# A change to a kernel

A Trainium2 kernel in Tile. Each change is traced through the code before it is run; then its result is given, and at the end why.

## The reference

~~~python
import numpy as np
import jax
import jax.numpy as jnp
def _softmax(x, axis=-1):
    return jax.nn.softmax(x, axis=axis)
def _gelu(x):
    return jax.nn.gelu(x, approximate=True)
def _silu(x):
    return jax.nn.silu(x)
def _sigmoid(x):
    return jax.nn.sigmoid(x)
def _layernorm(x, axis=-1, eps=1e-05):
    m = jnp.mean(x, axis=axis, keepdims=True)
    v = jnp.var(x, axis=axis, keepdims=True)
    return (x - m) / jnp.sqrt(v + eps)
def _scatter_add(tgt, idx, src, axis=0):
    return tgt.at[idx].add(src)
def _segment_sum(src, seg, n):
    return jax.ops.segment_sum(src, seg, n)
kernel_name = 'mk_macaron_d1_jaxref_r8_032874'
def setup_inputs(seed: int=0):
    np.random.seed(seed)
    _w = jnp.asarray
    def _L0_attn_setup():
        import jax, jax.numpy as jnp
        import numpy as np
        BATCH, SEQ, D_MODEL, N_HEADS, D_HEAD = (2, 256, 256, 16, 128)
        ATTN_SCALE = np.sqrt(D_HEAD).astype(np.float32)
        IGNORE = jnp.float32(-100000.0)
        key = jax.random.key(seed)
        ks = jax.random.split(key, 5)
        init = 1.0 / np.sqrt(D_MODEL)
        return {'x': jax.random.normal(ks[0], (BATCH, SEQ, D_MODEL), jnp.float32), 'W_Q': jax.random.normal(ks[1], (N_HEADS, D_MODEL, D_HEAD), jnp.float32) * init, 'W_K': jax.random.normal(ks[2], (N_HEADS, D_MODEL, D_HEAD), jnp.float32) * init, 'W_V': jax.random.normal(ks[3], (N_HEADS, D_MODEL, D_HEAD), jnp.float32) * init, 'W_O': jax.random.normal(ks[4], (N_HEADS, D_HEAD, D_MODEL), jnp.float32) * init, 'b_Q': jnp.zeros((N_HEADS, D_HEAD), jnp.float32), 'b_K': jnp.zeros((N_HEADS, D_HEAD), jnp.float32), 'b_V': jnp.zeros((N_HEADS, D_HEAD), jnp.float32), 'b_O': jnp.zeros((D_MODEL,), jnp.float32)}
    _L0_attn_in = _L0_attn_setup()
    def _L0_ffn_setup():
        import jax, jax.numpy as jnp
        import numpy as np
        H = 256
        E = 8
        TOP_K = 2
        I_MOE = 176
        I_SH = 704
        BS, NT = (2, 64)
        key = jax.random.key(seed)
        ks = jax.random.split(key, 7)
        s = lambda d: (1.0 / np.sqrt(d)).astype(np.float32)
        return {'hidden_states': jax.random.normal(ks[0], (BS, NT, H), jnp.float32), 'gate_w': jax.random.normal(ks[1], (E, H), jnp.float32) * s(H), 'w1': jax.random.normal(ks[2], (E, 2 * I_MOE, H), jnp.float32) * s(H), 'w2': jax.random.normal(ks[3], (E, H, I_MOE), jnp.float32) * s(I_MOE), 'shared_gate_up_w': jax.random.normal(ks[4], (2 * I_SH, H), jnp.float32) * s(H), 'shared_down_w': jax.random.normal(ks[5], (H, I_SH), jnp.float32) * s(I_SH), 'shared_gate_w': jax.random.normal(ks[6], (1, H), jnp.float32) * s(H)}
    _L0_ffn_in = _L0_ffn_setup()
    _d = {'L0_attn_x': _L0_attn_in['x'], 'L0_attn_W_Q': _L0_attn_in['W_Q'], 'L0_attn_W_K': _L0_attn_in['W_K'], 'L0_attn_W_V': _L0_attn_in['W_V'], 'L0_attn_W_O': _L0_attn_in['W_O'], 'L0_attn_b_Q': _L0_attn_in['b_Q'], 'L0_attn_b_K': _L0_attn_in['b_K'], 'L0_attn_b_V': _L0_attn_in['b_V'], 'L0_attn_b_O': _L0_attn_in['b_O'], 'L0_ffn_gate_w': _L0_ffn_in['gate_w'], 'L0_ffn_w1': _L0_ffn_in['w1'], 'L0_ffn_w2': _L0_ffn_in['w2'], 'L0_ffn_shared_gate_up_w': _L0_ffn_in['shared_gate_up_w'], 'L0_ffn_shared_down_w': _L0_ffn_in['shared_down_w'], 'L0_ffn_shared_gate_w': _L0_ffn_in['shared_gate_w']}
    _x0 = _d['L0_attn_x']
    _d['L0_attn_x'] = jax.random.normal(jax.random.fold_in(jax.random.key(seed), 1), (4, 256, 256), dtype=_x0.dtype)
    del _x0
    return _d
def reference(L0_attn_x, L0_attn_W_Q, L0_attn_W_K, L0_attn_W_V, L0_attn_W_O, L0_attn_b_Q, L0_attn_b_K, L0_attn_b_V, L0_attn_b_O, L0_ffn_gate_w, L0_ffn_w1, L0_ffn_w2, L0_ffn_shared_gate_up_w, L0_ffn_shared_down_w, L0_ffn_shared_gate_w):
    def _L0_attn_ref(x, W_Q, W_K, W_V, W_O, b_Q, b_K, b_V, b_O):
        import jax, jax.numpy as jnp
        import numpy as np
        BATCH, SEQ, D_MODEL, N_HEADS, D_HEAD = (2, 256, 256, 16, 128)
        ATTN_SCALE = np.sqrt(D_HEAD).astype(np.float32)
        IGNORE = jnp.float32(-100000.0)
        q = jnp.einsum('bpd,hde->bphe', x, W_Q) + b_Q
        k = jnp.einsum('bpd,hde->bphe', x, W_K) + b_K
        v = jnp.einsum('bpd,hde->bphe', x, W_V) + b_V
        scores = jnp.einsum('bqhe,bkhe->bhqk', q, k) / ATTN_SCALE
        S = x.shape[1]
        causal = jnp.tril(jnp.ones((S, S), bool))
        scores = jnp.where(causal, scores, IGNORE)
        attn = jax.nn.softmax(scores, axis=-1)
        z = jnp.einsum('bkhe,bhqk->bqhe', v, attn)
        out = jnp.einsum('bqhe,hed->bqd', z, W_O) + b_O
        return out
    def _L0_ffn_ref(hidden_states, gate_w, w1, w2, shared_gate_up_w, shared_down_w, shared_gate_w):
        import jax, jax.numpy as jnp
        import numpy as np
        H = 256
        E = 8
        TOP_K = 2
        I_MOE = 176
        I_SH = 704
        BS, NT = (2, 64)
        bs, nt, h = hidden_states.shape
        x = hidden_states.reshape(-1, h)
        T = x.shape[0]
        gu = x @ shared_gate_up_w.T
        g, u = jnp.split(gu, 2, axis=-1)
        shared = jax.nn.silu(g) * u @ shared_down_w.T
        shared = jax.nn.sigmoid(x @ shared_gate_w.T) * shared
        logits = x @ gate_w.T
        probs = jax.nn.softmax(logits.astype(jnp.float32), axis=-1)
        top_w, top_i = jax.lax.top_k(probs, TOP_K)
        top_w = top_w / jnp.sum(top_w, axis=-1, keepdims=True)
        combine = jnp.zeros((T, E), top_w.dtype).at[jnp.arange(T)[:, None], top_i].set(top_w)
        gu_e = jnp.einsum('th,eih->tei', x, w1)
        ge, ue = jnp.split(gu_e, 2, axis=-1)
        he = jax.nn.silu(ge) * ue
        ye = jnp.einsum('tei,ehi->teh', he, w2)
        out = jnp.einsum('teh,te->th', ye, combine.astype(x.dtype)) + shared
        return out.reshape(bs, nt, h)
    x = L0_attn_x
    x = x + 0.5 * _L0_ffn_ref(_layernorm(x, axis=-1), L0_ffn_gate_w, L0_ffn_w1, L0_ffn_w2, L0_ffn_shared_gate_up_w, L0_ffn_shared_down_w, L0_ffn_shared_gate_w)
    x = x + _L0_attn_ref(_layernorm(x, axis=-1), L0_attn_W_Q, L0_attn_W_K, L0_attn_W_V, L0_attn_W_O, L0_attn_b_Q, L0_attn_b_K, L0_attn_b_V, L0_attn_b_O)
    x = x + 0.5 * _L0_ffn_ref(_layernorm(x, axis=-1), L0_ffn_gate_w, L0_ffn_w1, L0_ffn_w2, L0_ffn_shared_gate_up_w, L0_ffn_shared_down_w, L0_ffn_shared_gate_w)
    return x
_drawn_inputs = setup_inputs
def setup_inputs(seed=0):
    import zlib
    import numpy as np
    out = dict(_drawn_inputs(seed))
    spreads = {'L0_attn_b_Q': (0.0, 0.1),
     'L0_attn_b_K': (0.0, 0.1),
     'L0_attn_b_V': (0.0, 0.1),
     'L0_attn_b_O': (0.0, 0.1)}
    factors = {}
    for name, (base, spread) in spreads.items():
        noise = np.random.default_rng([zlib.crc32(name.encode()), seed]).standard_normal(out[name].shape)
        drawn = base * np.exp(spread * noise) if base else spread * noise
        out[name] = jnp.asarray(drawn.astype(out[name].dtype))
    for name, factor in factors.items():
        out[name] = (out[name] * factor).astype(out[name].dtype)
    return out
~~~

## The kernel

This version passes the check below. Parts that the changes do not touch are left out, as marked.

~~~python
import math
from contextlib import ExitStack
import concourse.bass as bass
import concourse.tile as tile
from concourse import mybir
from concourse.masks import make_identity
from concourse._compat import with_exitstack
F32 = mybir.dt.float32
F32R = mybir.dt.float32r
BF16 = mybir.dt.bfloat16
I32 = mybir.dt.int32
AF = mybir.ActivationFunctionType
ALU = mybir.AluOpType
AX = mybir.AxisListType
P = 128
B, S, D = 4, 256, 256
H, DH = 16, 128
E, IM, ISH = 8, 176, 704
NT = B * S // P
TPB = 4
NB = NT // TPB
TB = TPB * P
DC = D // P
GU = 2 * IM
REST = IM - P
HALF = 64
NSC = ISH // P
GH = 2
NG = H // GH
SLOT_TILES = 2 * NT + E - 1
NEG = -1.0e30
LN_EPS = 1e-5
SCALE = 1.0 / math.sqrt(DH)
CONSTS = {
    "ident": P, "before": P, "iota": P, "mask": 3 * P, "rank": NT * E, "thr": E * NT,
    "edge": SLOT_TILES + 1, "tok": 2 * NT,
}
@with_exitstack
def tile_macaron(
    ctx: ExitStack,
    tc: tile.TileContext,
    x,
    w_route,
    w_gu,
# ... lines 45 to 57 stand in the diff
):
    nc = tc.nc
    const = ctx.enter_context(tc.tile_pool(name="const", bufs=1))
    work = ctx.enter_context(tc.tile_pool(name="work", bufs=2))
    small = ctx.enter_context(tc.tile_pool(name="small", bufs=1))
    psum = ctx.enter_context(tc.tile_pool(name="psum", bufs=2, space=bass.MemoryType.PSUM))
    dram = ctx.enter_context(tc.tile_pool(name="dram", bufs=1, space=bass.MemoryType.DRAM))
    def ps_a(name):
        return psum.tile([P, 512], F32, tag="a", name=name, bufs=4)
# ... lines 67 to 70 left out
    normed = dram.tile([B * S, D], F32, name="normed")
    results = dram.tile([SLOT_TILES * P, D], F32, name="results")
    def keep(name, shape, dtype=F32):
        return const.tile(list(shape), dtype, tag=name, name=name)
# ... lines 75 to 88 left out
    def area(name, phase, size, dtype):
        return work.tile([P, size], dtype, tag=name, name=f"{name}_{phase}", bufs=1)
    def area_a(phase):
        t = area("area_a", phase, E * DC * GU, F32R)
        if phase != 2:
            m["w1lo"] = t.rearrange("p (e i) -> p e i", e=E)
            m["w1lo_flat"] = t
            return
        m["wqk0"] = [[carve(t, (q * 2 + i) * W, [DC, GH * DH]) for i in range(2)] for q in range(2)]
        m["wo"] = [carve(t, (4 + i) * W, [GH, D]) for i in range(2)]
        m["wv"] = [carve(t, (6 + i) * W, [DC, GH * DH]) for i in range(2)]
        m["z"] = [[carve(t, 8 * W + i * TB, [TB]) for i in range(2)]]
    def area_b(phase):
        t1 = area("area_b1", phase, 6 * TB, F32R)
# ... lines 103 to 110 left out
    def area_c(phase):
        t1 = area("area_c1", phase, 2688, F32 if phase == 2 else F32R)
        t2 = area("area_c2", phase, 1536, F32)
        if phase == 2:
            m["q"] = [carve(t1, b * TB, [TB]) for b in range(2)]
            m["k"] = [carve(t1, (2 + b) * TB, [TB]) for b in range(2)]
            m["aT"].append(carve(t1, 4 * TB, [3 * P]))
            m["s"] = [carve(t2, b * 3 * P, [3, P]) for b in range(4)]
            return
        m["xgT"] = [[carve(t1, (b * 2 + i) * D, [DC, P]) for i in range(2)] for b in range(3)]
        m["hT"] = [carve(t1, 1536 + b * 384, [2, P]) for b in range(3)]
        m["hL"] = [carve(t1, 1536 + b * 384 + 256, [P]) for b in range(3)]
        m["xg"] = [carve(t2, b * D, [D]) for b in range(4)]
        m["y"] = [carve(t2, 1024 + b * D, [D]) for b in range(2)]
        J = SLOT_TILES
        m["past"] = carve(t2, 0, [2 * NT, J + 1])
# ... lines 127 to 139 stand in the diff
        at += size
    ident = part["ident"]
    mask = part["mask"].rearrange("p (b k) -> p b k", k=P)
    rank = part["rank"].rearrange("p (t e) -> p t e", e=E)
    thr = part["thr"].rearrange("p (e j) -> p e j", e=E)
    tok = part["tok"].rearrange("p (i t) -> p i t", i=2)
    def split(raw, hi, lo, lo_eng=None):
        nc.scalar.copy(hi, raw)
        (lo_eng or nc.vector).tensor_tensor(lo, raw, hi, ALU.subtract)
    def staged(name, shape, src, queue):
        t = work.tile(shape, F32, tag="stage", name=name, bufs=3)
        queue.dma_start(t, src)
        return t
    half = keep("half", [P, TPB])
    nc.gpsimd.memset(half, -0.5)
# ... lines 155 to 185 stand in the diff
    nc.gpsimd.memset(ones, 1.0)
    hid = [keep(f"hid{i}", [P, 2 * P]) for i in range(2)]
    for t in hid:
# ... lines 189 to 237 stand in the diff
            nc.sync.dma_start(
                normed[blk * TB : (blk + 1) * TB, :].rearrange("(t p) d -> p t d", p=P), t
            )
    def turn(blk, n):
        pts = [ps_b(f"lnp_{n}_{blk}_{dc}") for dc in range(DC)]
        for dc in range(DC):
            for tt in range(TPB):
                nc.tensor.transpose(
                    pts[dc][:, tt * P : (tt + 1) * P], xn[n, blk][:, tt, dc * P : (dc + 1) * P], ident
                )
            nc.scalar.copy(xT[blk][0][:, dc, :], pts[dc])
            nc.vector.tensor_tensor(xT[blk][1][:, dc, :], pts[dc], xT[blk][0][:, dc, :], ALU.subtract)
    lg = {}
    lT = {}
    def stat(n, name, shape=(P, NT), dt=F32):
        return small.tile(list(shape), dt, tag=name, name=f"{name}_{n}")
    def logits(blk, n):
        pl = ps_b(f"pl_{n}_{blk}")
        for dc in range(DC):
            passes(pl, [w[:, dc, :] for w in wr], [t[:, dc, :] for t in xT[blk]], dc == 0, dc == DC - 1)
        lT[blk] = work.tile([P, TB], F32, tag="h", name=f"lT_{n}_{blk}")
        nc.vector.tensor_copy(lT[blk][: E + 1, :], pl[: E + 1, :])
    def logits_turn(blk, n):
        if blk == 0:
            lg[n] = stat(n, "lg", (P, NT, E + 1))
        pt = ps_b(f"plt_{n}_{blk}")
        for tt in range(TPB):
            nc.tensor.transpose(
                pt[:, tt * 16 : tt * 16 + E + 1], lT[blk][: E + 1, tt * P : (tt + 1) * P],
                ident[: E + 1, : E + 1],
            )
        nc.vector.tensor_copy(
            lg[n][:, blk * TPB : (blk + 1) * TPB, :],
            pt[:, : TPB * 16].rearrange("p (t e) -> p t e", e=16)[:, :, : E + 1],
        )
    def route(n):
        lo = lg[n][:, :, :E]
        oh = stat(n, "oh", (P, 2, NT, E))
        gates = stat(n, "gates", (P, 3, NT))
        def spread(t):
            return t.unsqueeze(2).to_broadcast([P, NT, E])
        def first_max(src, k, oh_k):
            m = stat(n, f"m{k}")
            nc.vector.tensor_reduce(m, src, AX.X, ALU.max)
            eq = stat(n, "eq", (P, NT, E))
            nc.vector.tensor_tensor(eq, src, spread(m), ALU.is_equal)
            nc.vector.tensor_mul(eq, eq, rank)
            r = stat(n, "r")
            nc.vector.tensor_reduce(r, eq, AX.X, ALU.max)
            nc.vector.tensor_tensor(oh_k, eq, spread(r), ALU.is_equal)
            return m
        m1 = first_max(lo, 1, oh[:, 0])
        rest = stat(n, "rest", (P, NT, E))
        nc.vector.scalar_tensor_tensor(rest, oh[:, 0], -3.0e38, lo, ALU.mult, ALU.add)
        m2 = first_max(rest, 2, oh[:, 1])
# ... lines 293 to 298 stand in the diff
            pr[:, : (NT + 1) * E], before, both.rearrange("p t e -> p (t e)"), start=True, stop=False
        )
        for t in range(NT):
            nc.tensor.matmul(
                pr[:, (t + 1) * E : (NT + 1) * E].rearrange("p (t e) -> p t e", e=E),
                ones,
                both[:, t : t + 1, :].to_broadcast([P, NT - t, E]),
                start=False,
                stop=t == NT - 1,
# ... lines 308 to 310 left out
        more = stat(n, "more", (P, E, NT))
        nc.vector.tensor_tensor(
            more, rk[:, NT, :].unsqueeze(2).to_broadcast([P, E, NT]), thr, ALU.is_gt
# ... lines 314 to 328 left out
        slot = stat(n, "slot", (P, 2 * NT))
        nc.vector.tensor_reduce(slot, atk.rearrange("p k t e -> p (k t) e"), AX.X, ALU.add)
        J = SLOT_TILES
        past = m["past"]
        nc.vector.tensor_tensor(
            past,
            slot.unsqueeze(2).to_broadcast([P, 2 * NT, J + 1]),
            part["edge"].unsqueeze(1).to_broadcast([P, 2 * NT, J + 1]),
            ALU.is_ge,
        )
        tiles = stat(n, "tiles", (P, 2 * NT))
        nc.vector.tensor_reduce(tiles, past, AX.X, ALU.add)
        place = stat(n, "place", (P, 2 * NT))
        nc.vector.scalar_tensor_tensor(place, tiles, -float(P), slot, ALU.mult, ALU.add)
        nc.vector.tensor_scalar(place, place, float(P), None, ALU.add)
        yield gates, None, None
        nc.vector.tensor_tensor(past[:, :, :J], past[:, :, :J], past[:, :, 1:], ALU.subtract)
        here = m["here"]
        for i in range(2):
            for k in range(2):
                ts = slice(k * NT, (k + 1) * NT)
                nc.vector.tensor_tensor(
# ... lines 351 to 363 stand in the diff
        yield gates, None, None
        pi = ps_b(f"pi_{n}")
# ... lines 366 to 372 stand in the diff
            nc.vector.tensor_reduce(
                token, pi[:, : 2 * J].rearrange("p (i j) -> p j i", i=2), AX.X, ALU.add
            )
        done = stat(n, "done", (1, J, E))
        nc.vector.tensor_scalar(end[0:1], end[0:1], float(P), None, ALU.mult)
        nc.vector.tensor_tensor(
            done, end[0:1].unsqueeze(1).to_broadcast([1, J, E]),
            part["edge"][0:1, :J].unsqueeze(2).to_broadcast([1, J, E]), ALU.is_le,
        )
        ex = stat(n, "ex", (1, J))
        nc.vector.tensor_reduce(ex, done, AX.X, ALU.add)
        expert = stat(n, "expert", (1, J), I32)
# ... lines 385 to 395 stand in the diff
            out=m["xg"][j % 4],
            out_offset=None,
            in_=normed[:, :],
            in_offset=bass.IndirectOffsetOnAxis(ap=token[:, j : j + 1], axis=0),
            bounds_check=B * S - 1,
            oob_is_err=True,
        )
    def expert_a(n, j):
        pt = ps_b(f"pxg_{n}_{j}")
        for dc in range(DC):
            nc.tensor.transpose(
                pt[:, dc * P : (dc + 1) * P], m["xg"][j % 4][:, dc * P : (dc + 1) * P], ident
            )
        pt3 = pt[:, :D].rearrange("p (c t) -> p c t", c=DC)
        t = m["xgT"][j % 3]
        nc.scalar.copy(t[0], pt3)
        nc.vector.tensor_tensor(t[1], pt3, t[0], ALU.subtract)
# ... lines 413 to 418 left out
        for dc in range(DC):
# ... lines 420 to 433 left out
    def expert_c(n, j):
# ... lines 435 to 440 left out
        nc.scalar.copy(t.rearrange("p c t -> p (c t)"), ph[:, : 2 * P])
        nc.vector.tensor_tensor(m["hL"][j % 3], ph[:, :P], t[:, 0, :], ALU.subtract)
        nc.vector.tensor_tensor(t[HALF:, 1, :], ph[HALF:, P : 2 * P], t[HALF:, 1, :], ALU.subtract)
    def expert_d(n, j):
        e = chosen[j]
        py = ps_a(f"py_{n}_{j}")
        at = [bass.ds(e * (2 * D) + c * D, D) for c in range(2)]
        t = m["hT"][j % 3]
        passes(py[:, :D], (t[:, 0, :], m["hL"][j % 3]), [w[:, at[0]] for w in w2f], True, False)
        for i in range(2):
            nc.tensor.matmul(py[:, :D], t[:, 1, :], w2f[i][:, at[1]], start=False, stop=i == 1)
# ... lines 452 to 472 stand in the diff
            nc.vector.scalar_tensor_tensor(
                xx, back[t, k], gates[:, k, t : t + 1], xx, ALU.mult, ALU.add
            )
    def shared_up(blk, n):
        xs = xT[blk]
        for i, c in enumerate((NSC, *range(NSC))):
            nm = f"{n}_{blk}_{c}"
            last = c == NSC
            ps = []
            for k in range(1 if last else 2):
                p = ps_a(f"psh_{nm}_{k}")
                for dc in range(DC):
                    passes(
                        p, [w[:, 2 * c + k, dc, :] for w in wsgu], [t[:, dc, :] for t in xs],
                        dc == 0, dc == DC - 1,
                    )
                ps.append(p)
                if k == 0 and not last:
                    yield
            h = work.tile([P, TB], F32, tag="h", name=f"h_{nm}")
            hi = m["hid"][0 if last else 2 * c + 1]
            if last:
                up = slice(HALF, P)
                nc.scalar.activation(h[up], ps[0][:HALF], AF.Silu)
                nc.vector.tensor_mul(h[up], h[up], ps[0][up])
                nc.vector.tensor_copy(hi[up], h[up])
                nc.scalar.copy(hi[:HALF], hi[up])
                nc.vector.tensor_tensor(hi[up], h[up], hi[up], ALU.subtract)
            else:
                nc.scalar.activation(h, ps[0], AF.Silu)
                nc.vector.tensor_mul(h, h, ps[1])
                split(h, hi, m["hid"][2 * c + 2])
            yield
    def shared_down(blk, n, tt, gates):
        cols = slice(tt * P, (tt + 1) * P)
        po = ps_c(f"pso_{n}_{blk}_{tt}")
        for i in range(2):
            nc.tensor.matmul(
                po[:, :D], m["hid"][0][:, cols], wsdown[i][:, NSC, :], start=i == 0, stop=False
            )
        for c in range(NSC):
            passes(
                po[:, :D], [t[:, cols] for t in m["hid"][2 * c + 1 : 2 * c + 3]],
                [w[:, c, :] for w in wsdown], False, c == NSC - 1,
            )
# ... lines 518 to 542 stand in the diff
    units = [(g, blk, j) for g in range(NG) for blk in range(NB) for j in range(GH)]
    def project(i, name):
        g, blk, j = units[i]
        h = g * GH + j
        w = m[f"wqk{g % 2}"]["qk".index(name)]
        pp = ps_a(f"p{name}_{blk}_{h}")
        for dc in range(DC):
            passes(
                pp, [t[:, dc, j * DH : (j + 1) * DH] for t in w], [t[:, dc, :] for t in xT[blk]],
                dc == 0, dc == DC - 1,
            )
        if name == "q":
            nc.scalar.activation(m["q"][i % 2], pp, AF.Identity, bias=bq[:, h : h + 1])
        else:
            nc.vector.tensor_scalar(m["k"][i % 2], pp, bk[:, h : h + 1], None, ALU.add)
    def values(i, b):
        g, blk, _ = units[i]
# ... lines 560 to 571 left out
    def scores(i, b):
        o = b * S
        nm = f"{i}_{b}"
# ... lines 575 to 610 left out
        g, blk, j = units[i]
# ... lines 612 to 623 left out
    def project_out(i, b):
        g, blk, _ = units[i]
# ... lines 626 to 635 left out
    def attention_step(i, extra=()):
        extra = dict(extra)
# ... lines 638 to 655 left out
                project_out(i - 2, b)
            elif j == 1 and nxt:
                values(nxt, b)
        others(0)
        turn_scores(i, 0)
        turn_scores(i, 1)
        do(3)
        others(1)
# ... lines 664 to 711 stand in the diff
                expert_c(n, j - 1)
            if j + 2 < J:
# ... lines 714 to 830 stand in the diff
    from concourse.bass_utils import run_bass_kernel_spmd
    a = {n.removeprefix("L0_"): np.asarray(v) for n, v in inputs.items()}
    w1 = a["ffn_w1"].transpose(2, 0, 1)
    w1 = w1.reshape(DC, P, E, GU).transpose(1, 2, 0, 3)
    sgu = a["ffn_shared_gate_up_w"]
    g, u = sgu[:ISH], sgu[ISH:]
    n = NSC * P
    chunks = np.stack([g[:n].reshape(NSC, P, D), u[:n].reshape(NSC, P, D)], axis=1)
# ... lines 839 to 858 stand in the diff
    consts = {
        "ident": np.eye(P),
        "before": row[:, None] < row[None, :],
        "iota": np.tile(row, (P, 1)),
        "mask": np.concatenate([NEG * (row[:, None] < row[None, :] - o) for o in (0, P, 0)], axis=1),
        "rank": np.tile(E - np.arange(E), (P, NT)),
        "thr": np.tile(P * np.arange(NT), (P, E)),
        "edge": np.tile(P * np.arange(SLOT_TILES + 1), (P, 1)),
        "tok": np.concatenate([row[:, None].repeat(NT, axis=1), np.tile(P * np.arange(NT), (P, 1))], axis=1),
    }
    arrays["consts"] = np.concatenate([consts[n] for n in CONSTS], axis=1).astype(np.float32)
    arrays = {f"in_{n}": np.ascontiguousarray(v) for n, v in arrays.items()}
# ... lines 871 to 880 left out
~~~

## The check

Each version is built for the chip and then run in the instruction-level simulator with its race detector on. The run must end, and the outputs must be finite and agree with the reference within bounds. A version can fail by a data race, a semaphore race, a deadlock, NaN or inf, wrong values, a read of memory that it has not written, or a refusal by the build. The simulator fills memory that was never written with NaN and refuses most reads of bytes that still belong to an earlier tile. Tile gives a tile its slot at its first write; tiles of one tag take their slots in the order in which the code first writes them, while other ready work may be reordered; a deadlock over slots is found when the kernel is built. The race detector takes semaphore waits and drains, with what follows from them, as order. Queue order serves between TensorE's matmuls and transposes, except in the row-tile case below; on another engine it does not order a compute instruction's write after an earlier compute instruction's read, whatever the distance. It also counts as data races, when nothing orders them, two engines on one PSUM bank and 32-partition quadrant, reads included; two matmuls from different row tiles of one tiling mode into one bank and quadrant; and two Pool instructions in which different Q7 cores both read or both write the same 16 partitions, the cores being counted from each operand's start partition. A wait on an engine's compute instruction covers its earlier compute instructions. Most reads of SBUF or PSUM bytes last written under another tensor's name are refused, padding included.

## Change 1, to the kernel above

~~~diff
--- before.py
+++ after.py
@@ -45,13 +45,8 @@
     w_down,
     w_sgu,
     w_sdown,
-    w_q,
-    w_k,
-    w_v,
-    w_o,
-    b_q,
-    b_k,
-    b_v,
+    w_heads,
+    b_qkv,
     b_o,
     consts,
     out,
@@ -127,13 +122,10 @@
         m["here"] = carve(t2, 2 * NT * (J + 1), [2, 2 * NT, J], BF16)
         m["at"] = carve(t2, 1024, [2, NT, E])
     xt = [keep(f"x{blk}", [P, TPB, D]) for blk in range(NB)]
-    def load_x(blk):
-        for tt in range(TPB):
-            t = blk * TPB + tt
-            nc.sync.dma_start(xt[blk][:, tt, :], x[t * P : (t + 1) * P, :])
-    load_x(0)
+    def load_x(blk, t0, t1):
+        rows = slice((blk * TPB + t0) * P, (blk * TPB + t1) * P)
+        nc.sync.dma_start(xt[blk][:, t0:t1, :], x[rows, :].rearrange("(t p) d -> p t d", p=P))
     cst = keep("cst", [P, sum(CONSTS.values())])
-    nc.sync.dma_start(cst, consts)
     part, at = {}, 0
     for name, size in CONSTS.items():
         part[name] = cst[:, at : at + size]
@@ -155,31 +147,19 @@
     wr = [keep(f"wr{i}", [P, DC, P], F32R) for i in range(2)]
     for i in range(2):
         nc.gpsimd.memset(wr[i].bitcast(F32), 0.0)
-    raw = staged("wr_raw", [P, DC, E + 1], w_route, nc.scalar)
-    split(raw, wr[0][:, :, : E + 1], wr[1][:, :, : E + 1])
+    def router_weights():
+        raw = staged("wr_raw", [P, DC, E + 1], w_route, nc.sync)
+        split(raw, wr[0][:, :, : E + 1], wr[1][:, :, : E + 1])
     wsgu = [keep(f"wsgu{i}", [P, 11, DC, P], F32R) for i in range(2)]
     def sgu_weights(c):
         n = slice(c, min(c + 2, 11))
-        raw = staged(f"sgu{c}", [P, n.stop - n.start, DC, P], w_sgu[:, n], nc.scalar)
+        raw = staged(f"sgu{c}", [P, n.stop - n.start, DC, P], w_sgu[:, n], nc.sync)
         split(raw, wsgu[0][:, n], wsgu[1][:, n])
     wsdown = [keep(f"wsdown{i}", [P, NSC + 1, D], F32R) for i in range(2)]
-    nc.gpsimd.memset(wsdown[1][HALF:, NSC, :].bitcast(F32), 0.0)
     def sdown_weights(c):
-        if c < NSC:
-            n = slice(c, min(c + 2, NSC))
-            raw = staged(
-                f"sdown{c}", [P, n.stop - c, D],
-                w_sdown[n.start * P : n.stop * P, :].rearrange("(c p) d -> p c d", p=P), nc.sync,
-            )
-            split(raw, wsdown[0][:, n], wsdown[1][:, n])
-            return
-        raw = work.tile([P, D], F32, tag="stage", name="sdown_half", bufs=3)
-        for i in range(2):
-            nc.sync.dma_start(raw[i * HALF : (i + 1) * HALF, :], w_sdown[NSC * P :, :])
-        nc.scalar.copy(wsdown[0][:, NSC, :], raw)
-        nc.vector.tensor_tensor(
-            wsdown[1][:HALF, NSC, :], raw[:HALF], wsdown[0][:HALF, NSC, :], ALU.subtract
-        )
+        n = slice(c, c + 2)
+        raw = staged(f"sdown{c}", [P, 2, D], w_sdown[:, n], nc.sync)
+        split(raw, wsdown[0][:, n], wsdown[1][:, n])
     one8 = keep("one8", [P, E])
     nc.gpsimd.memset(one8, 1.0)
     ones = keep("ones", [P, P], BF16)
@@ -189,49 +169,41 @@
         nc.gpsimd.memset(t[:, P:], 0.0)
     w1hi = keep("w1hi", [P, E, DC * GU], F32R)
     w2 = [keep(f"w2{i}", [P, E, 2, D], F32R) for i in range(2)]
-    for i in range(2):
-        nc.gpsimd.memset(w2[i][:, :, 1, :].bitcast(F32), 0.0)
     before = keep("before", [P, P], BF16)
     def gu_weights(n, e, lo_eng):
         raw = staged(f"w1_{n}_{e}", [P, DC * GU], w_gu[:, e, :], nc.sync)
         if n == 1:
             nc.scalar.copy(w1hi[:, e], raw)
         lo_eng.tensor_tensor(m["w1lo"][:, e], raw, w1hi[:, e], ALU.subtract)
-    def down_weights(e):
-        es = slice(e, e + 1)
-        raw = work.tile([P, 1, 2, D], F32, tag="stage", name=f"w2_{e}", bufs=3)
-        nc.sync.dma_start(raw[:, :, 0, :], w_down[es, :P, :].rearrange("e p d -> p e d"))
-        for i in range(2):
-            nc.sync.dma_start(
-                raw[i * HALF : i * HALF + REST, :, 1, :],
-                w_down[es, P:, :].rearrange("e p d -> p e d"),
-            )
-        split(raw[:, :, 0, :], w2[0][:, es, 0, :], w2[1][:, es, 0, :])
-        for i in range(2):
-            rows = slice(i * HALF, i * HALF + REST)
-            nc.scalar.copy(w2[0][rows, es, 1, :], raw[rows, :, 1, :])
-        nc.vector.tensor_tensor(
-            w2[1][:REST, es, 1, :], raw[:REST, :, 1, :], w2[0][:REST, es, 1, :], ALU.subtract
-        )
+    def down_weights(e, lo_eng):
+        raw = staged(f"w2_{e}", [P, 2, D], w_down[e], nc.sync)
+        split(raw, w2[0][:, e], w2[1][:, e], lo_eng)
     def passes(ps, ws, xs, start, stop):
         for i, (a, b) in enumerate(((0, 0), (0, 1), (1, 0))):
             nc.tensor.matmul(ps, ws[a], xs[b], start=start and i == 0, stop=stop and i == 2)
     xT = [[keep(f"xT{blk}{i}", [P, DC, TB], F32R) for i in range(2)] for blk in range(NB)]
     xn = {}
+    mvs, rss = {}, {}
+    def stats(blk, n, tt):
+        nm = f"{n}_{blk}"
+        if tt == 0:
+            mvs[blk] = small.tile([P, TPB, 2], F32, tag="mv", name=f"mv_{nm}", bufs=2)
+        st = small.tile([P, 6], F32, tag="st", name=f"st_{nm}_{tt}", bufs=4)
+        nc.vector.bn_stats(st, xt[blk][:, tt, :])
+        return lambda: nc.vector.bn_aggr(mvs[blk][:, tt, :], st)
+    def root(blk, n):
+        rss[blk] = rs = small.tile([P, TPB], F32, tag="rs", name=f"rs_{n}_{blk}", bufs=2)
+        nc.vector.tensor_scalar(rs, mvs[blk][:, :, 1], LN_EPS, None, ALU.add)
+        nc.gpsimd.tensor_tensor(rs, rs, half, ALU.pow)
+    def measure(blk, n):
+        for f in [stats(blk, n, tt) for tt in range(TPB)]:
+            f()
+        root(blk, n)
     def norm(blk, n):
-        nm = f"{n}_{blk}"
-        mv = small.tile([P, TPB, 2], F32, tag="mv", name=f"mv_{nm}", bufs=2)
-        for tt in range(TPB):
-            st = small.tile([P, 6], F32, tag="st", name=f"st_{nm}_{tt}", bufs=2)
-            nc.vector.bn_stats(st, xt[blk][:, tt, :])
-            nc.vector.bn_aggr(mv[:, tt, :], st)
-        rs = small.tile([P, TPB], F32, tag="rs", name=f"rs_{nm}", bufs=2)
-        nc.vector.tensor_scalar(rs, mv[:, :, 1], LN_EPS, None, ALU.add)
-        nc.gpsimd.tensor_tensor(rs, rs, half, ALU.pow)
-        xn[n, blk] = t = work.tile([P, TPB, D], F32, tag="xn", name=f"xn_{nm}", bufs=1)
+        xn[n, blk] = t = work.tile([P, TPB, D], F32, tag="xn", name=f"xn_{n}_{blk}", bufs=1)
         for tt in range(TPB):
             nc.vector.tensor_scalar(
-                t[:, tt, :], xt[blk][:, tt, :], mv[:, tt, 0:1], rs[:, tt : tt + 1],
+                t[:, tt, :], xt[blk][:, tt, :], mvs[blk][:, tt, 0:1], rss[blk][:, tt : tt + 1],
                 ALU.subtract, ALU.mult,
             )
         if n != 2:
@@ -293,6 +265,11 @@
         both = stat(n, "both", (P, NT + 1, E), BF16)
         nc.vector.memset(both[:, NT, :], 0.0)
         nc.vector.tensor_tensor(both[:, :NT, :], oh[:, 0], oh[:, 1], ALU.add)
+        nc.vector.tensor_sub(gates[:, 0, :], m1, m2)
+        nc.vector.tensor_sub(gates[:, 1, :], m2, m1)
+        nc.vector.tensor_copy(gates[:, 2, :], lg[n][:, :, E])
+        nc.scalar.activation(gates, gates, AF.Tanh, scale=0.5)
+        nc.vector.tensor_scalar(gates, gates, 0.25, 0.25, ALU.mult, ALU.add)
         yield gates, None, None
         pr = ps_b(f"pr_{n}")
         nc.tensor.matmul(
@@ -351,13 +328,12 @@
                     here[:, i, ts, :], past[:, ts, :J],
                     tok[:, i, :].unsqueeze(2).to_broadcast([P, NT, J]), ALU.mult,
                 )
-        lanes = []
+        lanes = work.tile([P, 2 * NT, P], BF16, tag="xn", name=f"lanes_{n}", bufs=1)
         for k in range(2):
-            lane = work.tile([P, NT, P], BF16, tag="h", name=f"lane_{n}_{k}")
-            lanes.append(lane)
+            ts = slice(k * NT, (k + 1) * NT)
             nc.vector.tensor_tensor(
-                lane,
-                place[:, k * NT : (k + 1) * NT].unsqueeze(2).to_broadcast([P, NT, P]),
+                lanes[:, ts, :],
+                place[:, ts].unsqueeze(2).to_broadcast([P, NT, P]),
                 part["iota"].unsqueeze(1).to_broadcast([P, NT, P]),
                 ALU.is_equal,
             )
@@ -366,7 +342,7 @@
         for t in range(2 * NT):
             nc.tensor.matmul(
                 pi[:, : 2 * J].rearrange("p (i j) -> p i j", i=2),
-                lanes[t // NT][:, t % NT, :], here[:, :, t, :], start=t == 0, stop=t == 2 * NT - 1,
+                lanes[:, t, :], here[:, :, t, :], start=t == 0, stop=t == 2 * NT - 1,
             )
         token = stat(n, "token", (P, J), I32)
         with nc.allow_low_precision("whole numbers below 1024"):
@@ -385,11 +361,6 @@
         nc.vector.tensor_scalar(expert, ex, float(E - 1), None, ALU.min)
         slot_i = stat(n, "slot_i", (P, 2 * NT), I32)
         nc.vector.tensor_copy(slot_i, slot)
-        nc.vector.tensor_sub(gates[:, 0, :], m1, m2)
-        nc.vector.tensor_sub(gates[:, 1, :], m2, m1)
-        nc.vector.tensor_copy(gates[:, 2, :], lg[n][:, :, E])
-        nc.scalar.activation(gates, gates, AF.Tanh, scale=0.5)
-        nc.vector.tensor_scalar(gates, gates, 0.25, 0.25, ALU.mult, ALU.add)
         yield gates, (expert, token), slot_i
     def fetch(j, token):
         nc.gpsimd.indirect_dma_start(
@@ -452,21 +423,23 @@
         nc.scalar.copy(m["y"][j % 2], py[:, :D])
         nc.sync.dma_start(results[j * P : (j + 1) * P, :], m["y"][j % 2])
     back = {}
-    def fetch_back(blk, n, slot):
-        for tt in range(TPB):
-            t = blk * TPB + tt
-            for k in range(2):
-                back[t, k] = g = work.tile([P, D], F32, tag="back", name=f"back_{n}_{t}_{k}", bufs=4)
-                nc.gpsimd.indirect_dma_start(
-                    out=g,
-                    out_offset=None,
-                    in_=results[:, :],
-                    in_offset=bass.IndirectOffsetOnAxis(
-                        ap=slot[:, k * NT + t : k * NT + t + 1], axis=0
-                    ),
-                    bounds_check=SLOT_TILES * P - 1,
-                    oob_is_err=True,
-                )
+    def fetch_back(t, n, slot):
+        for k in range(2):
+            if t < 2:
+                g = m["xg"][2 * t + k]
+            else:
+                g = work.tile([P, D], F32, tag="back", name=f"back_{n}_{t}_{k}", bufs=4)
+            back[t, k] = g
+            nc.gpsimd.indirect_dma_start(
+                out=g,
+                out_offset=None,
+                in_=results[:, :],
+                in_offset=bass.IndirectOffsetOnAxis(
+                    ap=slot[:, k * NT + t : k * NT + t + 1], axis=0
+                ),
+                bounds_check=SLOT_TILES * P - 1,
+                oob_is_err=True,
+            )
     def combine(t, gates):
         xx = xt[t // TPB][:, t % TPB, :]
         for k in range(2):
@@ -518,25 +491,15 @@
         xx = xt[blk][:, tt, :]
         t = blk * TPB + tt
         nc.vector.scalar_tensor_tensor(xx, po[:, :D], gates[:, 2, t : t + 1], xx, ALU.mult, ALU.add)
-    bq, bk, bv = (keep(f"b{n}", [P, H]) for n in "qkv")
+    bqkv = keep("bqkv", [P, 3, H])
+    bq, bk, bv = (bqkv[:, i, :] for i in range(3))
     bo = keep("bo", [P, D])
     def biases():
-        for t, src in ((bq, b_q), (bk, b_k), (bv, b_v)):
-            nc.sync.dma_start(t, src)
+        nc.sync.dma_start(bqkv, b_qkv)
         nc.sync.dma_start(bo, b_o.partition_broadcast(P))
     raws = {}
     def load_head(g, name):
-        hs = slice(g * GH, (g + 1) * GH)
-        src = {"q": w_q, "k": w_k, "v": w_v, "o": w_o}[name]
-        raws[name] = raw = work.tile([P, DC, GH * DH], F32, tag="stage", name=f"w{name}_raw{g}", bufs=3)
-        if name == "o":
-            nc.sync.dma_start(raw, src[hs].rearrange("h p d -> p h d"))
-        else:
-            for dc in range(DC):
-                nc.sync.dma_start(
-                    raw[:, dc].rearrange("p (h e) -> p h e", h=GH),
-                    src[hs, dc * P : (dc + 1) * P, :].rearrange("h p e -> p h e"),
-                )
+        raws[name] = staged(f"w{name}_raw{g}", [P, 2, GH * DH], w_heads[g, "qkvo".index(name)], nc.sync)
     def split_head(g, name):
         w = {"q": m[f"wqk{g % 2}"][0], "k": m[f"wqk{g % 2}"][1], "v": m["wv"], "o": m["wo"]}[name]
         split(raws[name], w[0], w[1], nc.gpsimd)
@@ -664,48 +627,53 @@
         do(4)
         weigh(i)
         do(5)
-    def weave(main, extra):
-        for i, _ in enumerate(main):
-            for f in extra.get(i, ()):
-                f()
     def add_bo(blk):
         nc.vector.tensor_add(xt[blk], xt[blk], bo.unsqueeze(1).to_broadcast([P, TPB, D]))
-    def ffn_head(n, prefix, extra):
+    def up_then_down(blk, n, state):
+        yield from shared_up(blk, n)
+        for tt in range(TPB):
+            shared_down(blk, n, tt, state["gates"])
+            yield
+    def weave(main, steps, plan):
+        for i in range(steps):
+            if next(main, main) is main:
+                break
+            for f in plan.get(i, ()):
+                f()
+    def ffn(n, ahead, plan, tail_plan):
         state = {}
         def routing():
-            state["gates"], tiles, slot = next(state["steps"])
+            if "steps" not in state:
+                state["steps"] = route(n)
+            state["gates"], tiles, state["slot"] = next(state["steps"])
             if tiles:
                 state["expert"], state["token"] = tiles
-                state["slot"] = slot
-        def begin():
-            state["steps"] = route(n)
-            routing()
-        def main():
-            yield from shared_up(0, n)
-            for tt in range(TPB):
-                shared_down(0, n, tt, state["gates"])
-                yield
-        plan = {
-            0: [lambda: norm(1, n), lambda: logits(0, n)],
-            1: [lambda: turn(1, n)],
-            2: [lambda: logits_turn(0, n), lambda: logits(1, n)],
-            3: [lambda: logits_turn(1, n)],
-            4: [begin],
-            6: [routing],
-            7: [routing],
-            9: [routing, lambda: [fetch(j, state["token"]) for j in range(2)]],
-            13: [lambda: expert_a(n, 0)],
-            14: [lambda: expert_a(n, 1)],
+        def first_fetches():
+            for j in range(4):
+                fetch(j, state["token"])
+        act = {
+            "measure": lambda blk: measure(blk, n),
+            "norm": lambda blk: norm(blk, n),
+            "turn": lambda blk: turn(blk, n),
+            "logits": lambda blk: logits(blk, n),
+            "lturn": lambda blk: logits_turn(blk, n),
+            "route": lambda _: routing(),
+            "fetch": lambda _: first_fetches(),
+            "a": lambda j: expert_a(n, j),
         }
-        for k, fs in extra.items():
-            plan.setdefault(k, []).extend(fs)
-        weave(main(), plan)
-        return state
-    def experts(n, state):
+        def planned(plan):
+            return {
+                k: [f if callable(f) else (lambda f=f: act[f[0]](f[1])) for f in fs]
+                for k, fs in plan.items()
+            }
+        count = 11 + TPB
+        weave(up_then_down(0, n, state), count, planned(plan))
+        rest = up_then_down(1, n, state)
+        weave(rest, ahead, {k - count: v for k, v in planned(plan).items()})
         J = SLOT_TILES
         for j in range(J + 2):
-            if j + 2 < J:
-                fetch(j + 2, state["token"])
+            if j + 4 < J:
+                fetch(j + 4, state["token"])
             if j < J:
                 expert_b(n, j, state["expert"])
             if 1 <= j <= J:
@@ -714,117 +682,141 @@
                 expert_a(n, j + 2)
             if j >= 2:
                 expert_d(n, j - 2)
-    def ffn_tail(n, state, extra):
-        def main():
-            yield from shared_up(1, n)
-            for tt in range(TPB):
-                shared_down(1, n, tt, state["gates"])
-                yield
-        fetch_back(0, n, state["slot"])
-        weave(main(), extra)
+        weave(rest, count, tail_plan(state))
+    def also(plan, more):
+        for k, fs in more:
+            plan.setdefault(k, []).extend(fs)
+        return plan
+    def heads(g, *names):
+        return [lambda n=n: load_head(g, n) for n in names]
+    def splits(g, *names):
+        return [lambda n=n: split_head(g, n) for n in names]
     for area_x in (area_a, area_b, area_c):
         area_x(1)
+    load_x(0, 0, 2)
+    load_x(0, 2, 4)
+    measure(0, 1)
+    nc.sync.dma_start(cst[:, :P], consts[:, :P])
     sgu_weights(10)
+    router_weights()
     norm(0, 1)
-    load_x(1)
+    sgu_weights(0)
+    load_x(1, 0, 4)
+    nc.sync.dma_start(cst[:, P:], consts[:, P:])
     turn(0, 1)
-    for c in range(0, 10, 2):
-        sgu_weights(c)
-    nc.vector.tensor_copy(before, part["before"])
-    heads = lambda g, *names: [lambda n=n: load_head(g, n) for n in names]
-    splits = lambda g, *names: [lambda n=n: split_head(g, n) for n in names]
-    state = ffn_head(
-        1,
-        None,
-        {
-            1: [lambda: sdown_weights(NSC)],
-            3: [lambda: sdown_weights(0)],
-            4: [lambda: sdown_weights(2)],
-            5: [lambda: sdown_weights(4)],
-            **{6 + e: [lambda e=e: gu_weights(1, e, nc.vector if e % 2 else nc.gpsimd), lambda e=e: down_weights(e)] for e in range(E)},
-            14: [lambda: expert_a(1, 1), biases],
-        },
-    )
-    experts(1, state)
-    area_a(2)
-    gates = state["gates"]
-    com = lambda t: (lambda: combine(t, gates))
-    ffn_tail(
-        1,
-        state,
-        {
+    def tail1(state):
+        gates, slot = state["gates"], state["slot"]
+        def come(t):
+            combine(t, gates)
+            stats(t // TPB, 2, t % TPB)()
+        state1.update(state, come=come)
+        area_a(2)
+        for t in range(TPB):
+            fetch_back(t, 1, slot)
+        return {
             0: heads(0, "q", "k", "v"),
-            3: splits(0, "q"),
-            4: splits(0, "k"),
-            5: splits(0, "v") + heads(0, "o"),
-            6: [com(0)],
-            8: [com(1)],
-            9: splits(0, "o"),
-            10: [com(2)],
-            11: [com(3), lambda: fetch_back(1, 1, state["slot"]), lambda: norm(0, 2)],
-            13: [lambda: turn(0, 2)],
-        },
-    )
+            1: splits(0, "q"),
+            2: splits(0, "k"),
+            3: [lambda: come(0), *splits(0, "v"), *heads(0, "o")],
+            5: [lambda: come(1)],
+            6: splits(0, "o"),
+            7: [lambda: come(2)],
+            8: [lambda: come(3), lambda: root(0, 2)],
+            9: [lambda: [fetch_back(TPB + t, 1, slot) for t in range(TPB)], lambda: norm(0, 2)],
+            10: [lambda: turn(0, 2)],
+        }
+    state1 = {}
+    plan = {
+        0: [("measure", 1)],
+        1: [lambda: sgu_weights(2), ("norm", 1)],
+        2: [("turn", 1), ("logits", 0)],
+        3: [lambda: sgu_weights(4), ("lturn", 0)],
+        4: [("logits", 1)],
+        5: [lambda: sgu_weights(6), ("lturn", 1)],
+        6: [("route", 0), lambda: nc.vector.tensor_copy(before, part["before"])],
+        7: [lambda: sgu_weights(8)],
+        8: [("route", 0), lambda: sdown_weights(4)],
+        9: [("route", 0), lambda: sdown_weights(0)],
+        10: [lambda: sdown_weights(2)],
+        12: [("route", 0), ("fetch", 0), biases],
+        16: [("a", 0)],
+        17: [("a", 1)],
+    }
+    also(plan, [(3 + e, [lambda e=e: gu_weights(1, e, nc.gpsimd)]) for e in range(E)])
+    also(plan, [(8 + e, [lambda e=e: down_weights(e, nc.vector)]) for e in range(E)])
+    ffn(1, 3, plan, tail1)
     area_b(2)
     area_c(2)
     project(0, "q")
     project(0, "k")
     values(0, 0)
     for tt in range(TPB):
-        combine(TPB + tt, gates)
+        state1["come"](TPB + tt)
+    root(1, 2)
     values(0, 1)
     last = len(units) - 1
     for i in range(last + 1):
         g, r = divmod(i, 4)
         extra = {}
         if i == 0:
-            extra[1] = [lambda: norm(1, 2)]
-            extra[4] = [lambda: turn(1, 2), lambda: add_bo(0)]
+            extra = {1: [lambda: norm(1, 2)], 3: [lambda: turn(1, 2)], 5: [lambda: add_bo(0)]}
         if i == 1:
-            extra[4] = [lambda: add_bo(1)]
+            extra = {5: [lambda: add_bo(1)]}
         if g + 1 < NG:
-            if r == 0:
-                extra.setdefault(2, []).extend(heads(g + 1, "q", "k"))
-                extra.setdefault(5, []).extend(splits(g + 1, "q"))
-            if r == 1:
-                extra.setdefault(2, []).extend(splits(g + 1, "k"))
-                extra.setdefault(5, []).extend(heads(g + 1, "v"))
-            if r == 2:
-                extra.setdefault(2, []).extend(splits(g + 1, "v"))
-        if g > 0:
-            if r == 0:
-                extra.setdefault(4, []).extend(heads(g, "o"))
-            if r == 1:
-                extra.setdefault(1, []).extend(splits(g, "o"))
+            also(extra, {
+                0: [(2, heads(g + 1, "q", "k")), (5, splits(g + 1, "q"))],
+                1: [(2, splits(g + 1, "k")), (5, heads(g + 1, "v"))],
+                2: [(2, splits(g + 1, "v"))],
+                3: [],
+            }[r])
+        if g > 0 and r == 0:
+            also(extra, [(4, heads(g, "o"))])
+        if g > 0 and r == 1:
+            also(extra, [(1, splits(g, "o"))])
         if i == last:
-            extra[0] = [lambda: norm(0, 3)]
-            extra[4] = [lambda: turn(0, 3)]
+            extra = {
+                2: [lambda: measure(0, 3)], 4: [lambda: norm(0, 3)], 5: [lambda: turn(0, 3)]
+            }
         attention_step(i, extra)
     for b in range(2):
         project_out(last - 1, b)
     for area_x in (area_a, area_b, area_c):
         area_x(3)
-    state = ffn_head(
-        3, None, {e: [lambda e=e: gu_weights(3, e, nc.gpsimd)] for e in range(E)}
-    )
-    experts(3, state)
-    gates = state["gates"]
-    def finish(t):
-        combine(t, gates)
+    def tail3(state):
+        gates, slot = state["gates"], state["slot"]
+        def finish(t):
+            combine(t, gates)
+            if t < TPB:
+                write(t)
+        for t in range(NT):
+            fetch_back(t, 3, slot)
+        return {
+            3: [lambda: finish(0)],
+            5: [lambda: finish(1)],
+            7: [lambda: finish(2)],
+            8: [lambda: finish(3)],
+            9: [lambda: finish(4)],
+            10: [lambda: write(4), lambda: finish(5), lambda: write(5)],
+            11: [lambda: finish(6), lambda: write(6), lambda: finish(7), lambda: write(7)],
+        }
+    def write(t):
         nc.sync.dma_start(out[t * P : (t + 1) * P, :], xt[t // TPB][:, t % TPB, :])
-    fin = lambda t: (lambda: finish(t))
-    ffn_tail(
-        3,
-        state,
-        {
-            6: [fin(0)],
-            8: [fin(1)],
-            10: [fin(2)],
-            11: [fin(3), lambda: fetch_back(1, 3, state["slot"])],
-        },
-    )
-    for tt in range(TPB):
-        finish(TPB + tt)
+    plan = {
+        0: [("measure", 1)],
+        1: [("logits", 0)],
+        2: [("norm", 1)],
+        3: [("lturn", 0)],
+        4: [("turn", 1)],
+        5: [("logits", 1)],
+        6: [("lturn", 1)],
+        7: [("route", 0)],
+        9: [("route", 0)],
+        10: [("route", 0)],
+        13: [("route", 0), ("fetch", 0)],
+        15: [("a", 0), ("a", 1)],
+    }
+    also(plan, [(e, [lambda e=e: gu_weights(3, e, nc.gpsimd)]) for e in range(E)])
+    ffn(3, 1, plan, tail3)
 def kernel(**inputs):
     import numpy as np
     import concourse.bacc as bacc
@@ -839,20 +831,26 @@
     sgu = np.concatenate([chunks.reshape(2 * n, D), g[n:], u[n:]], axis=0)
     sgu = sgu.reshape(2 * NSC + 1, P, DC, P).transpose(3, 0, 2, 1)
     route = np.concatenate([a["ffn_gate_w"], a["ffn_shared_gate_w"]], axis=0)
+    w2 = a["ffn_w2"].transpose(0, 2, 1)
+    rest = np.pad(w2[:, P:], ((0, 0), (0, HALF - REST), (0, 0)))
+    down = np.stack([w2[:, :P], np.concatenate([rest, rest], axis=1)], axis=2)
+    sdown = a["ffn_shared_down_w"].T
+    sdown = np.concatenate([sdown, sdown[n:]], axis=0).reshape(NSC + 1, P, D).transpose(1, 0, 2)
+    heads = [
+        a[f"attn_W_{n}"].reshape(NG, GH, DC, P, DH).transpose(0, 3, 2, 1, 4).reshape(NG, P, DC, GH * DH)
+        for n in "QKV"
+    ]
+    heads.append(a["attn_W_O"].reshape(NG, GH, DH, D).transpose(0, 2, 1, 3))
+    heads = np.stack(heads, axis=1)
     arrays = {
         "x": a["attn_x"].reshape(B * S, D),
         "w_route": route.T.reshape(DC, P, E + 1).transpose(1, 0, 2),
         "w_gu": w1.reshape(P, E, DC * GU),
-        "w_down": a["ffn_w2"].transpose(0, 2, 1),
+        "w_down": down,
         "w_sgu": sgu,
-        "w_sdown": a["ffn_shared_down_w"].T,
-        "w_q": a["attn_W_Q"],
-        "w_k": a["attn_W_K"],
-        "w_v": a["attn_W_V"],
-        "w_o": a["attn_W_O"],
-        "b_q": a["attn_b_Q"].T,
-        "b_k": a["attn_b_K"].T,
-        "b_v": a["attn_b_V"].T,
+        "w_sdown": sdown,
+        "w_heads": heads,
+        "b_qkv": np.stack([a[f"attn_b_{n}"].T for n in "QKV"], axis=1),
         "b_o": a["attn_b_O"],
     }
     row = np.arange(P)
~~~

### Trace

1. Inventory, in diff order.
- Arguments: `w_q..b_v` become `w_heads` and `b_qkv`.
- `load_x` takes a tile range, and the `cst` load moves and splits.
- Router, sgu and sdown weights are staged on `nc.sync`. The `wsdown[1]` and `w2` memsets are gone.
- `stats`/`root`/`measure` are split out of `norm`, with tags `mv`, `rs` (bufs 2) and `st` (bufs 4).
- Gates are computed before the first yield of `route`. `lanes` moves to tag `xn`.
- `fetch_back` works per tile, with `m["xg"]` for t < 2 and tag `back` otherwise.
- Biases and heads are single DMAs.
- `weave`, `ffn`, plans and tails are rewritten. Host arrays are repacked.

2. Arguments and host packing. The dict order `w_sgu, w_sdown, w_heads, b_qkv, b_o` matches the parameter order. Q/K/V reshape to (NG, GH, DC, P, DH) and transpose to (NG, P, DC, GH*DH), which is [8, 128, 2, 256]. O becomes (NG, 128, 2, 256). Stacked on axis 1, `w_heads[g, i]` is [128, 2, 256], equal to the staged tile. `b_qkv` is [128, 3, 16]. Closed.

3. Do the removed memsets leave unwritten bytes? `down` is [E, 128, 2, 256], with rows 48..63 and 112..127 of chunk 1 zero from `np.pad`. `split(raw, w2[0][:, e], w2[1][:, e])` writes every byte for e = 0..7. `w2[1]` rows 64..111 of chunk 1 now hold w_lo where zero stood. Those rows meet the lo half of hT, so the product gains a lo*lo term, which is harmless. `sdown_weights` at 0, 2, 4 covers chunks 0..5, and chunk 5 gains the same small term. Closed by the full writes.

4. Statistics. `measure` writes four `st` tiles before the first `bn_aggr`, and `bufs=4` holds them. `come` calls `stats(...)()` at once. `mvs[0]` for n = 2 is created at t = 0, filled through t = 3 at key 8, and `root(0, 2)` follows in that key. Block 1 follows the same pattern after `ffn`. Closed.

5. Weights against their use in the first weave. The sgu chunks 2, 4, 6, 8 are traced at keys 1, 3, 5, 7. Shared chunk c = 1 starts at i = 3, c = 2 at 5, c = 3 at 7, c = 4 at 9. The sdown splits come at 8, 9, 10, and the first `shared_down` at i = 11. `before` is written at key 6, and its matmul belongs to the second `route` call, at key 8. The four yields of `route` are drawn at 6, 8, 9, 12, so `fetch` at 12 has `token`. In ffn 3 the draws are 7, 9, 10, 13. Both give gates before i = 11.

6. Slots. `lanes` is 16*128*2 = 4096 bytes, as is `xn` (4*256*4). Xn of block 1 is last read in `turn(1)`, before `lanes`. For `stage` (bufs 3), heads q, k, v fill three slots and o is loaded after the q and k splits. For `back` (bufs 4), t = 2, 3 fill the four slots and t = 4 then waits for `combine(2)`. That combine needs only earlier fetches, so no cycle shows. In tail1 the fetch of t = 6 waits for `combine(4)`, which needs projections whose Pool splits precede that fetch.

7. `xg`. Four fetches go ahead, and at trip j `fetch(j + 4)` refills slot j % 4, which `expert_a(j)` read two trips earlier. In the tail, `fetch_back` refills slots 0..3 after the last `expert_a`. `area_c(2)` comes only after `ffn` returns. Tile orders these through its tracked accesses.

8. Do the generators run to their end? `shared_up` yields once for `c = NSC`, then twice for each of five chunks, so 11. `shared_down` adds four, at yields 12, 13, 14, 15. The first weave takes 15 `next` calls, so all of block 0 is done. `rest` takes `ahead` calls, then the tail weave takes what remains, up to 15. Nothing is skipped, but the index in the tail depends on `ahead`.

9. ffn 1, `ahead = 3`. Tail index i draws yield i + 4. `shared_down(1, tt)` is yield 12 + tt, so i = 8, 9, 10, 11. The tail1 plan touches block 0 through `come(0..3)`, and block 1 through `come` only after `ffn` returns, when all its shared adds are traced. Closed.

10. ffn 3, `ffn(3, 1, plan, tail3)`. With `ahead = 1`, tail index i draws yield i + 2. `shared_down(1, 0)` falls at i = 10, tt = 1 at 11, tt = 2 at 12 and tt = 3 at 13. Does each `write` come after its tile's shared add? For t = 0..3 the adds were made in the first weave, so keys 3, 5, 7, 8 are right. Key 10 runs after yield 12, so `write(4)` holds tile 4's shared add and the combine from key 9.

11. The same key holds `finish(5), write(5)`. Tile 5 is block 1, tt = 1, and its `scalar_tensor_tensor(xx, po[:, :D], gates[:, 2, t : t + 1], xx, ...)` is traced only at i = 11. `write(5)` therefore copies `xt[1][:, 1, :]` to `out` without it. Tile keeps the traced order: the later add is a write after that read and must wait for the DMA.

12. Key 11 runs after yield 13 (tt = 1). It holds `write(6)` and `write(7)`, while tt = 2 and tt = 3 come at i = 12 and 13. No `out` write follows: `finish` writes only for `t < TPB`, and nothing comes after `ffn(3, ...)`. Output rows 640..1023 lack the last FFN's shared-expert term. The keys would fit `ahead = 3`, where adds fall at 8..11, but the call passes 1.

13. Size of the loss: `gates[:, 2]` is half the sigmoid, and the term is a 704-wide silu product through the down weights, a visible fraction of one per element over three of eight tiles. The values remain finite. A tolerance loose enough to swallow this is unlikely.

14. Forecast. Build, slots and written bytes show no fault in the printed lines. The early writes of tiles 5, 6 and 7 are fixed by the traced order on every schedule, so the run should end with finite outputs that differ from the reference.

Verdict before the run: it gives wrong values (chance of passing: 4 in 100).

### Result

The version gave wrong values.

~~~text
output 0 (4, 256, 256): relative error 8.599e-02 (under 2e-2 is asked for); farthest at (3, 99, 230): 2.901765823364258 for 3.9569334983825684
~~~

## Trying a fix

Steps 11 and 12 found it. The farthest element (3, 99, 230) is output row 867, in tile 6, whose `write(6)` at key 11 precedes its shared add at 12. Writes 5, 6 and 7 belong at keys 11, 12 and 13; `ahead` stays 1.

~~~diff
--- before.py
+++ after.py
@@ -797,6 +797,8 @@
             8: [lambda: finish(3)],
             9: [lambda: finish(4)],
-            10: [lambda: write(4), lambda: finish(5), lambda: write(5)],
-            11: [lambda: finish(6), lambda: write(6), lambda: finish(7), lambda: write(7)],
+            10: [lambda: write(4), lambda: finish(5)],
+            11: [lambda: write(5), lambda: finish(6), lambda: finish(7)],
+            12: [lambda: write(6)],
+            13: [lambda: write(7)],
         }
     def write(t):
~~~

Tail index i draws yield i + 2, so indices 10 to 13 trace the adds of tiles 4 to 7, and each write now follows its own add and combine. Index 13 draws yield 15, the last, so its plan still runs before the generator ends. No tile, slot or DMA is added. The remaining risk is a second numerical fault under this one; the lost term alone seems large enough to explain the error. Chance of passing: 91 in 100.

The patched version passed the check.

The run confirms the plan keys: the values pass once the three stores follow their adds, and no second fault showed. The patched version was not run on a chip. The patch cures the fault and adds no needless order. It gives up only the early stores of tiles 5 to 7. Passing 3 instead of 1 to the second `ffn` call would be another place to mend, untried here.

## Why change 1 failed

Tile's dependency tracking keeps the traced order of a store and a later update of the same rows, so a plan key has to be checked against the generator's own yield count. Before the change, `ffn_tail` drew the whole generator first, and the closing `for tt in range(TPB): finish(TPB + tt)` stored block 1 only after that. A chip would return the same incomplete rows, because the program itself stores them too early; not run there.

The trace in hindsight. The forecast was right, and steps 10 to 12 decided it by counting yields against plan keys; those steps hold. One clause of step 6 is too strong: `combine(4)` reads `back`, `gates` and `xt` and no projection result, so it does not need the projections; it is only traced after them. The verdict does not rest on that clause.

Step 13 judged the size of the loss by estimate, and the message settles it. The patched version keeps the repacked weights, the slot reuse and `ahead = 1`, and changes only the plan keys. Its pass therefore bears out the conclusions of steps 3, 6 and 7 for this check: the extra lo*lo terms, the `back` and `xn` slots and the reuse of `m["xg"]` do no harm there.

To carry over. Where a generator is advanced by a count and side actions are keyed by index, recompute for each call the index at which the last update that a store must carry falls, and check that the store is keyed no earlier. The same key is enough here, since `weave` draws the generator before it runs the actions of that key. A plan that fits one head start can be wrong for another.
